# A change to a kernel

A Trainium2 kernel in Tile. Each change is traced through the code before it is run; then its result is given, and at the end why.

## The inputs

From the reference program:

~~~python
kernel_name = 'mk_conv_seq_d2_conv_nchw512_f4ee38'
~~~

The reference program's inputs, by name, type and shape:

~~~text
x: float32 [8, 512, 32, 32]
L0_conv_gn_weight: float32 [512]
L0_conv_gn_bias: float32 [512]
L0_conv_w_qkv: float32 [1536, 512]
L0_conv_b_qkv: float32 [1536]
L0_conv_w_proj: float32 [512, 512]
L0_conv_b_proj: float32 [512]
L1_conv_gamma: float32 [512]
L1_conv_beta: float32 [512]
L1_conv_q_w: float32 [512, 512]
L1_conv_q_b: float32 [512]
L1_conv_k_w: float32 [512, 512]
L1_conv_k_b: float32 [512]
L1_conv_v_w: float32 [512, 512]
L1_conv_v_b: float32 [512]
L1_conv_p_w: float32 [512, 512]
L1_conv_p_b: float32 [512]
~~~

## The kernel

This version passes the check below. Parts that the changes do not touch are left out, as marked.

~~~python
from contextlib import ExitStack
import concourse.bass as bass
import concourse.tile as tile
from concourse import mybir
from concourse.bass import ds, ts
from concourse.masks import make_identity
from concourse._compat import with_exitstack
F32 = mybir.dt.float32
I32 = mybir.dt.int32
AF = mybir.ActivationFunctionType
ALU = mybir.AluOpType
AX = mybir.AxisListType
P = 128
# ... lines 14 to 27 left out
):
    nc = tc.nc
    B, C, T = x.shape
# ... lines 31 to 49 left out
    def matmul(*args, **kw):
        tc.keep_in_program_order(nc.tensor.matmul(*args, **kw))
    def transpose(*args):
        tc.keep_in_program_order(nc.tensor.transpose(*args))
# ... lines 54 to 60 left out
    dram = ctx.enter_context(tc.tile_pool(name="dram", bufs=1, space=bass.MemoryType.DRAM))
    products = {n: dram.tile([C, C], F32, name=f"product_{n}") for n in "mz"}
    weights = {"q": w[0], "k": w[1], "v": w[2], "p": w[3], **products}
    class GroupNorm:
        def __init__(self, layer, uid, pinned=False):
# ... lines 66 to 68 left out
        def half_stats(self, c, half, xh):
            if self.st[c] is None:
                self.st[c] = small.tile([P, 2, 6], F32, tag="bnst", bufs=8, name=f"bnst_{self.uid}_{c}")
            stats = nc.vector.bn_stats(self.st[c][:, half, :], xh)
            if self.pinned:
                tc.keep_in_program_order(stats)
        def end_stats(self, c):
            nc.vector.bn_aggr(self.mv[:, c, :], self.st[c])
        def stats(self, c, xt):
            for i in range(2):
                self.half_stats(c, i, xt[:, ts(i, HT)])
# ... lines 80 to 103 left out
        def apply(self, engine, dst, src, c):
            s, b = self.s[:, c : c + 1], self.b[:, c : c + 1]
            if engine is nc.scalar:
                tc.keep_in_program_order(nc.scalar.activation(dst, src, AF.Identity, bias=b, scale=s))
            else:
                engine.tensor_scalar(dst, src, s, b, ALU.mult, ALU.add)
    def left_sums(lo, hi, s124, add, sub):
        n = len(lo)
        s1, s2, s4 = ([f(j) for j in range(n)] for f in s124)
        a11, a21, a12, a22 = [l[0] for l in lo], [l[1] for l in lo], [h[0] for h in hi], [h[1] for h in hi]
        steps = [lambda j=j: add(s1[j], a21[j], a22[j]) for j in range(n)]
        steps += [lambda j=j: sub(s2[j], s1[j], a11[j]) for j in range(n)]
        steps += [lambda j=j: sub(a21[j], a11[j], a21[j]) for j in range(n)]
        steps += [lambda j=j: sub(s4[j], a12[j], s2[j]) for j in range(n)]
        return {1: a11, 2: a12, 3: s4, 4: a22, 5: s1, 6: s2, 7: a21}, steps
    def right_sums(lo, hi, t124, sub):
# ... lines 120 to 122 left out
        steps = [lambda j=j: sub(t1[j], b12[j], b11[j]) for j in range(n)]
        steps += [lambda j=j: sub(t2[j], b22[j], t1[j]) for j in range(n)]
        steps += [lambda j=j: sub(b12[j], b22[j], b12[j]) for j in range(n)]
        steps += [lambda j=j: sub(t4[j], b21[j], t2[j]) for j in range(n)]
        return {1: b11, 2: b21, 3: b22, 4: t4, 5: t1, 6: t2, 7: b12}, steps
    def main_path(ctx):
        big = ctx.enter_context(tc.tile_pool(name="big", bufs=NBIG))
        wpool = ctx.enter_context(tc.tile_pool(name="wpool", bufs=3))
# ... lines 131 to 135 left out
        def big_tile(name, shape=(P, T)):
            return big.tile(list(shape), F32, tag="big", name=name)
        def pair_tile(name):
            return big_tile(name, (P, 2, HT))
# ... lines 140 to 143 left out
        def psum_pools(stage, bufs):
            finish()
            ps_stack.close()
            ps_pools[:] = [
                ps_stack.enter_context(
                    tc.tile_pool(name=f"ps_{stage}_{n}", bufs=bufs, space=bass.MemoryType.PSUM)
                ) for n in "abc"
            ]
        def load_x(b, c, what):
            t = big_tile(f"{what}_{b}_{c}")
            nc.sync.dma_start(t, x[b, c * P : (c + 1) * P, :])
            return t
        background = []
        def run_background(n):
            for _ in range(min(n, len(background))):
                background.pop(0)()
# ... lines 160 to 163 left out
        def wino(uid, mm, done, middle=(6, 2, 5, 7), hooks=(), after=(), back=2):
            hooks = list(hooks)
# ... lines 166 to 172 left out
            def step(p):
# ... lines 174 to 193 left out
                run_background(back)
                for f in hooks.pop(0) if hooks else ():
                    f()
            step(1)
            finish()
            for p in middle:
                step(p)
            tail.extend([lambda: step(4), lambda: step(3), *after])
        wdram = {n: dram.tile([P, 7, 2, C // 2], F32, name=f"sums_{n}") for n in weights}
        def weight_factors(t):
            return {p: t[:, ORDER.index(p), :, :] for p in range(1, 8)}
        def prepare(n):
            t = wpool.tile([P, 7, 2, C // 2], F32, tag="w", name=f"prepare_{n}")
            half = lambda kh, mh: weights[n][ts(kh, C // 2), ts(mh, C // 2)].rearrange("(k p) m -> p k m", p=P)
            f = weight_factors(t)
            for p, kh, mh in ((1, 0, 0), (7, 0, 1), (4, 1, 1), (2, 1, 0)):
                nc.sync.dma_start(f[p], half(kh, mh))
            _, steps = left_sums(
                [(f[1], f[7])], [(f[2], f[4])], (lambda j: f[5], lambda j: f[6], lambda j: f[3]),
                lambda *a: tc.keep_in_program_order(nc.vector.tensor_add(*a)),
                lambda *a: tc.keep_in_program_order(nc.vector.tensor_sub(*a)),
            )
# ... lines 216 to 227 stand in the diff
            ):
                tc.keep_in_program_order(nc.gpsimd.tensor_tensor(dst, x, y, op))
# ... lines 230 to 238 stand in the diff
            if uses:
                n = uses.pop(0)
                t = wpool.tile([P, 7 * C], F32, tag="w", name=f"w_{n[0]}_{len(uses)}")
                if isinstance(n, tuple):
                    t = t.rearrange("p (i j m) -> p i j m", i=4, j=7)
                    i = n[1]
                    t = t[:, : 4 - i]
                    nc.sync.dma_start(t, wdram2[n[0]][:, 4 * i : 4 + 3 * i])
                else:
                    t = t.rearrange("p (i k m) -> p i k m", i=7, k=2)
                    nc.sync.dma_start(t, wdram[n])
                loaded.append((n, t))
        def weight_part(n):
            name, t = loaded.pop(0)
            assert name == n
            return t
        def weight(n):
            return weight_factors(weight_part(n))
        def image_factors(h, uid, sub=nc.vector.tensor_sub):
            tiles = [pair_tile(f"t{i}_{uid}") for i in (1, 2, 4)]
            halves = lambda t: (t[:, :HT], t[:, HT:])
            return right_sums(
                [halves(t) for t in h[:2]], [halves(t) for t in h[2:]],
                [lambda j, t=t: t[:, j, :] for t in tiles], sub,
            )
        def by_channel(wf, hf, uid, done, **kw):
            def mm(p, i, ps, start):
                for k in range(2):
                    matmul(ps, wf[p][:, k, ts(i, P)], hf[p][k], start=start and k == 0, stop=k == 1, skip_group_check=True)
            wino(uid, mm, done, **kw)
        def by_token(wf, hf, name, **kw):
            out = [big_tile(f"{name}_{j}", (P, 2, C)) for j in range(NS // 2)]
            def mm(p, i, ps, start):
                for jj in range(2):
                    for k in range(2):
                        matmul(
                            ps[:, ts(jj, C // 2)], hf[p][k][:, ts(2 * i + jj, P)], wf[p][:, k, :],
                            start=start and (jj, k) == (0, 0), stop=(jj, k) == (1, 1), skip_group_check=True,
                        )
            def done(i, r, c, ps, u):
                dst = out[2 * c + i][:, :, ts(r, C // 2)]
                src = ps.rearrange("p (a b) -> p a b", a=2)
                if u is None:
                    nc.scalar.copy(dst, src)
                else:
                    nc.vector.tensor_add(dst, src, u.rearrange("p (a b) -> p a b", a=2))
            wino(name, mm, done, **kw)
            return out
        def biased(out, bias):
            def done(i, r, c, ps, u):
                oc = 2 * r + i
                dst = out[oc][:, ts(c, HT)]
                if u is None:
                    nc.scalar.activation(dst, ps, AF.Identity, bias=bias[:, oc : oc + 1])
                else:
                    nc.vector.scalar_tensor_tensor(dst, ps, bias[:, oc : oc + 1], u, ALU.add, ALU.add)
            return done
        def channel_tiles(name):
            return [big_tile(f"{name}_{c}") for c in range(KC)]
        def conv(wf, hf, bias, name, **kw):
            out = channel_tiles(name)
            by_channel(wf, hf, name, biased(out, bias), **kw)
            return out
        def inner_factors(hf, uid, pin=lambda ins: ins):
            f, steps = {}, []
            for p in ORDER:
                t = big_tile(f"inner{p}_{uid}", (P, 4, 2 * P))
                t1, t2, t3, t4 = (t[:, i, :] for i in range(4))
                b11, b12, b21, b22 = (hf[p][k][:, ts(i, 2 * P)] for k in range(2) for i in range(2))
                f[p] = {1: b11, 2: b21, 3: b22, 4: t4, 5: t1, 6: t2, 7: t3}
                def make(ops=((t1, b12, b11), (t2, b22, t1), (t3, b22, b12), (t4, b21, t2))):
                    for dst, x, y in ops:
                        pin(nc.gpsimd.tensor_tensor(dst, x, y, ALU.subtract))
                steps.append(make)
            return f, steps
        def query_factors(f, uid):
            t = big_tile(f"inner_{uid}", (P, 4, 2 * P))
            s1, s2, s3, s4 = (t[:, i, :] for i in range(4))
            a11, a21, a12, a22 = (f[k][:, ts(i, 2 * P)] for k in range(2) for i in range(2))
            for dst, x, y, op in (
                (s1, a21, a22, ALU.add), (s2, s1, a11, ALU.subtract), (s3, a11, a21, ALU.subtract),
                (s4, a12, s2, ALU.subtract),
            ):
                tc.keep_in_program_order(nc.gpsimd.tensor_tensor(dst, x, y, op))
            return {1: a11, 2: a12, 3: s4, 4: a22, 5: s1, 6: s2, 7: s3}
        def inner_steps(uid, parity, k, mm, add, y, x, extra, after7, final, early=()):
# ... lines 325 to 354 left out
                    extra(1, 1, True, False)
                elif j == 7:
                    mm(ps["b"], 7, False)
                    add(y(1, 1), ps["b"], [tmp["c5"]])
                    extra(1, 1, False, True)
                elif j == 3:
                    mm(ps["c"], 3, False)
                    add(y(0, 1), ps["c"], [tmp["u2"]])
                    extra(0, 1, False, True)
                elif j == 4:
                    mm(ps["b"], 4, False)
                    put(y(1, 0), "b", (1, 0))
                    extra(1, 0, True, True)
                run_background(1)
            step(1)
            finish()
            for g in early:
                g()
            for j in (6, 2, 5, 7):
                step(j)
            for g in after7:
# ... lines 376 to 382 stand in the diff
                if len(places) == 2 and places[0][0] == places[1][0] and places[0][1] < places[1][1]:
                    t = out[2 * places[0][0] + r].rearrange("p (c q n) -> p c q n", c=2, q=2)
                    return [t[:, :, cc, :]]
                return [
                    out[2 * i + r].rearrange("p (c q n) -> p c q n", c=2, q=2)[:, c : c + 1, cc, :] for i, c in places
                ]
            def add(dst, ps, x):
                n = max(len(dst), len(x))
                for i in range(n):
                    d = dst[i] if len(dst) == n else dst[0][:, i : i + 1, :]
                    psi = ps[:, i : i + 1, :] if n > 1 else ps
                    xi = x[i] if len(x) == n else x[0][:, i : i + 1, :]
                    if isinstance(d, tuple):
                        d, oc = d
                        nc.vector.scalar_tensor_tensor(d, psi, bias[:, oc : oc + 1], xi, ALU.add, ALU.add)
                    else:
                        nc.vector.tensor_add(d, psi, xi)
            def more(dst, x, y, r, cc):
                (d,), (x,), (y,) = (blocks([at], r, cc) for at in (dst, x, y))
                nc.gpsimd.tensor_tensor(d, x, y, ALU.add)
            def biased_half(i, c):
                if bias is not None:
                    for r in range(2):
                        oc = 2 * i + r
                        t = out[oc][:, ts(c, HT)]
                        tc.keep_in_program_order(nc.scalar.activation(t, t, AF.Identity, bias=bias[:, oc : oc + 1]))
            def pair(s, products, y, x, final):
                def written(r, cc):
                    to = blocks(y, r, cc)
                    if s < 3 or bias is None:
                        return to
                    return [(t, 2 * i + r) for t, (i, _) in zip(to, y)]
# ... lines 415 to 421 stand in the diff
                            more((0, 1), (0, 1), (1, 1), r, cc)
                        if done:
                            more((1, 1), (1, 0), (1, 1), r, cc)
                inner_steps(
                    f"{name}_{s}", s % 2, len(products), mm, add, written, x and (lambda *at: blocks(x, *at)),
                    extra, hooks.pop(0) if hooks else (), final,
                )
            weights2 = [weight_part((n, 0))]
            pair(0, (1, 5), [(1, 0), (1, 1)], None, [])
            pair(1, (2, 6), [(0, 0), (0, 1)], [(1, 0), (1, 0)], [load_weight, lambda: biased_half(0, 0)])
            weights2.append(weight_part((n, 1)))
            pair(2, (7,), [(1, 0)], [(0, 1)], [lambda: biased_half(1, 1)])
            pair(3, (3, 4), [(0, 1), (1, 0)], [(0, 1), (1, 0)], [load_weight, *after])
            return out
        def reciprocals(total, uid, across, queue=nc.sync):
            sums = acc_tile(f"sums_{uid}")[:, : 2 * P].rearrange("p (a b) -> p a b", a=2)
            for i in range(4):
                matmul(sums[ts(i, 32), :, :], ones[:, :32], total[:, :, ts(i, P)], start=True, stop=True)
            rc = rpool.tile([P, 2, P], F32, tag="rc", name=f"rc_{uid}")
            nc.vector.reciprocal(rc, sums)
            nc.vector.tensor_tensor(low_recs, low_recs, rc, ALU.min)
# ... lines 443 to 450 left out
            else:
                r = rpool.tile([P, HT], F32, tag="r", name=f"r_{uid}")
                for j in range(2):
                    row = rows[j : j + 1].rearrange("j i n -> j (i n)")
                    queue.dma_start(r[ts(j, 64), :], row.to_broadcast([64, HT]))
            return r
        def attention0(b, q, k, v, a, extra):
            n = 0
            for hp in range(KC):
                for tb in (0, 1) if hp < KC - 1 else (1, 0):
                    uid = f"0_{b}_{hp}_{tb}"
                    total = pair_tile(f"sum_{uid}")
                    es = []
                    for s in range(NS):
                        sc = ps_pools[(0, 2, 1)[n % 3]].tile([P, 2, HT], F32, tag="sc", name=f"sc_{uid}_{s}")
                        n += 1
                        for j in range(2):
                            matmul(
                                sc[:, j, :], k[hp][ts(j, 64), ts(s, P)], q[hp][ts(j, 64), ts(tb, HT)],
                                start=True, stop=True,
                            )
                        e = pair_tile(f"e_{uid}_{s}")
                        nc.scalar.activation(e, sc, AF.Exp, scale=(C // 8) ** -0.5)
                        if s == 1:
                            nc.vector.tensor_add(total, es[0], e)
                        elif s > 1:
                            nc.vector.tensor_add(total, total, e)
                        es.append(e)
                    for f in extra.pop(0) if extra else ():
                        f()
                    av = acc_tile(f"av_{uid}")
# ... lines 482 to 488 stand in the diff
                        f()
                    dst = a[hp][:, ts(tb, HT)]
                    nc.scalar.copy(dst, av)
                    last = (hp, tb) == (KC - 1, 0)
                    r = reciprocals(total, uid, False, nc.scalar if last else nc.sync)
                    if not last:
                        nc.gpsimd.tensor_tensor(dst, dst, r, ALU.mult)
                    else:
                        scaled = lambda dst=dst, r=r: tc.keep_in_program_order(nc.vector.tensor_mul(dst, dst, r))
            assert not extra
            return scaled
        def scores1(f, gf, gsteps, first, uid, stats):
            scale = C**-0.5
            e = {(c, cc, r): pair_tile(f"e_{uid}_{c}{cc}{r}") for r in range(2) for c in range(2) for cc in range(2)}
            total = pair_tile(f"sum_{uid}")
            parts = [pair_tile(f"sum{r}_{uid}") for r in range(2)]
            g2 = {1: first}
            def factors(p):
                g2[p] = query_factors(gf[p], f"{p}_{uid}")
            def blocks(at, r, cc):
                return [e[at[1], cc, at[0]][:, :, ts(r, 2 * P)]]
            def add(dst, ps, x):
                nc.vector.tensor_add(dst[0], ps, x[0])
            def more(dst, x, y, r, cc):
                tc.keep_in_program_order(
# ... lines 514 to 518 left out
            def add_up(r, c):
                on = lambda dst, x, y: lambda: tc.keep_in_program_order(nc.gpsimd.tensor_tensor(dst, x, y, ALU.add))
# ... lines 521 to 526 left out
            def product(s, p, y, x, before, small, after7=(), final=()):
                def mm(ps, j, start):
                    for i in range(2):
                        matmul(
                            ps[:, i, :], f[p][j][:, ts(i, P)], g2[p][j], start=start and i == 0, stop=True, skip_group_check=True
# ... lines 532 to 537 left out
                inner_steps(
                    f"{uid}_{s}", s % 2, 2, mm, add, lambda *at: blocks(y, *at), x and (lambda *at: blocks(x, *at)),
                    extra, after7, final, [lambda: background.extend(small), *(lambda q=q: factors(q) for q in before)],
                )
            product(0, 1, (1, 0), None, [2], stats[:3] + gsteps[:2])
            product(1, 2, (0, 0), (1, 0), [5], gsteps[2:4], (), [lambda: exps(0, 0)])
            product(2, 5, (1, 1), None, [6, 4], gsteps[4:] + stats[3:5])
            product(3, 6, (1, 0), (1, 0), [7, 3], [])
            product(4, 7, (1, 0), (1, 0), [], stats[5:7])
            product(5, 3, (0, 1), (0, 1), [], stats[7:10] + add_up(0, 0), [lambda: exps(1, 1)], [lambda: exps(0, 1)])
            product(
                6, 4, (1, 0), (1, 0), [], stats[10:] + add_up(1, 1) + add_up(0, 1), (),
                [lambda: exps(1, 0), lambda: background.extend(add_up(1, 0) + steps)],
# ... lines 551 to 553 left out
            fs, steps = right_sums(
# ... lines 555 to 558 left out
            return total, {p: [x[:, i, :] for x in fs[p] for i in range(2)] for p in fs}
        def values1(b, zf, ef, r, xt, uid, hooks):
            def mm(p, i, ps, start):
                for k in range(4):
                    matmul(
                        ps, zf[p][k // 2][:, k % 2, ts(i, P)], ef[p][k], start=start and k == 0, stop=k == 3, skip_group_check=True
                    )
            def done(i, row, c, ps, u):
# ... lines 567 to 573 left out
                xh = xt[oc][:, ts(c, HT)]
                nc.vector.scalar_tensor_tensor(xh, o, obias[1][:, oc : oc + 1], xh, ALU.add, ALU.add)
                nc.sync.dma_start(out[b, oc * P : (oc + 1) * P, ts(c, HT)], xh)
            wino(f"av_{uid}", mm, done, middle=(2, 5, 6, 7), hooks=hooks, back=4)
        def raw(n, i):
            ts_ = [pair_tile(f"raw{n}_{h}") for h in range(2)]
            for kc in range(KC):
                nc.sync.dma_start(ts_[kc // 2][:, kc % 2, :], w[i, ts(kc, P), :])
# ... lines 582 to 587 left out
        def natural(wt, nm, banks):
# ... lines 589 to 591 left out
            for kc in range(KC):
                for o in range(KC):
                    transpose(pt[o][:, ts(kc, P)], wt[kc][:, ts(o, P)], ident)
            spread(lambda o, copy: tc.keep_in_program_order(copy(t[o], pt[o])), KC)
            return t
        def product(lhs, rhs, nm, hooks=()):
            hooks = dict(hooks)
            ts_ = [pair_tile(f"prod{nm}_{h}") for h in range(2)]
            for ic in range(KC):
                ps = ps_tile("a", f"ps_w{nm}_{ic}")
                for kc in range(KC):
                    matmul(ps, lhs[kc][:, ts(ic, P)], rhs[kc], start=(kc == 0), stop=(kc == KC - 1))
                    if ic * KC + kc in hooks:
                        hooks[ic * KC + kc]()
                nc.scalar.copy(ts_[ic // 2][:, ic % 2, :], ps)
                if ic % 2:
                    nc.sync.dma_start(
                        products[nm][ts(ic // 2, C // 2), :].rearrange("(kc p) o -> p kc o", p=P), ts_[ic // 2]
                    )
        def bias_products(lhs):
            n = len(lhs)
            ps = acc_tile("ps_bias")
            for kc in range(KC):
                for i, (m, vec) in enumerate(lhs):
                    matmul(ps[32 * i : 32 * i + 1, :], pcol(vec, kc), m[kc], start=(kc == 0), stop=(kc == KC - 1))
            row = big_tile("bias_rows")
            rows = dram.tile([n, C], F32, name="bias_rows_dram")
# ... lines 619 to 625 left out
        def prologue():
            raw_k = raw("k", 5)
            raw_q = raw("q", 4)
            h0 = [load_x(0, c, "h0") for c in range(KC)]
            first = {n: prepare(n) for n in "vqk"}
            wk = natural(raw_k, "k", ("a", "b"))
            wq = natural(raw_q, "q", ("c", "acc"))
            norm = GroupNorm(0, "0_0", pinned=True)
            for c in range(KC):
                norm.stats(c, h0[c])
            hf, steps = image_factors(h0, "h0_0")
            def normed():
                norm.affine(acc_tile("gvar_0_0")[:, :KC])
                for c in range(KC):
                    norm.apply(nc.scalar if c % 2 else nc.gpsimd, h0[c], h0[c], c)
            product(
                wq, wk, "m", {6: lambda: norm.group_mean(acc_tile("gmean_0_0")[:, :KC]), 9: normed},
            )
            raw_v = raw("v", 6)
            raw_p = raw("p", 7)
            for f in first["v"][1]:
                f()
            background.extend(steps)
            for n in "qk":
                background.extend(first[n][1])
# ... lines 651 to 657 stand in the diff
            q = conv(weight_factors(first["q"][0]), hf, pcols("bq0"), "q0_0")
            keep2("q", first["q"][0])
            keep2("k", first["k"][0])
            t, steps = prepare("m")
            k = conv(weight_factors(first["k"][0]), hf, pcols("bk0"), "k0_0", hooks=[[], [], [], [], steps])
            finish()
            keep2("m", t)
            raw_p0 = raw("p0", 3)
            wv = natural(raw_v, "v", "bc")
            norm1.group_mean(acc_tile("gmean_0_1")[:, :KC])
            product(wv, raw_p, "z")
            norm1.affine(acc_tile("gvar_0_1")[:, :KC])
            bias = bias_products([(wk, "bq1"), (raw_p, "bv1"), (raw_p0, "bv0")])
            later = []
            for n in "pz":
                t, steps = prepare(n)
                later.append(steps)
                later.append([lambda n=n, t=t: keep(n, t), load_weight])
            later.append([
                lambda: tc.keep_in_program_order(nc.vector.tensor_copy(ubias, bias[0])),
                lambda: tc.keep_in_program_order(nc.vector.tensor_add(obias[1], bias[1], pcols("bp1"))),
# ... lines 679 to 685 stand in the diff
        def load_again(b, c, what):
            t = big_tile(f"{what}_{b}_{c}")
            nc.sync.dma_start(t, spills[b][c])
            return t
        def all_background():
            run_background(len(background))
        def begun(load, norm, b, what):
            t = [None] * KC
            def start(c):
                t[c] = load(b, c, what)
            return (
# ... lines 697 to 702 stand in the diff
            def residual(i, r, c, ps, u):
                oc = 2 * r + i
                xh = xt[oc][:, ts(c, HT)]
                tc.keep_in_program_order(
                    nc.vector.scalar_tensor_tensor(xh, ps, obias[0][:, oc : oc + 1], xh, ALU.add, ALU.add)
                )
                if (r, c) == (1, 1):
                    rest.append(lambda: tc.keep_in_program_order(nc.vector.tensor_add(xh, xh, u)))
                elif u is not None:
                    nc.vector.tensor_add(xh, xh, u)
                stats.append(lambda: norm.half_stats(oc, c, xh))
                if c == 1 - r:
                    stats.append(lambda: norm.end_stats(oc))
            def add_rest():
                for f in rest:
                    f()
            def store():
                spills[b] = spool.tile([KC, P, T], F32, tag="spill", name=f"spill_{b}")
                for c in range(KC):
                    nc.sync.dma_start(spills[b][c], xt[c])
            by_channel(
                weight("p"), af, f"p_{b}", residual, middle=(5, 6, 7, 2), hooks=[[], [], hooks, [], [add_rest]],
                after=[load_weight, store],
            )
            return norm, stats
        def norm_hooks(norm, uid):
            return [
# ... lines 730 to 745 stand in the diff
                mean.append(lambda: norm.group_mean(acc_tile(f"gmean_0_{b + 1}")[:, :KC]))
                affine.append(lambda: norm.affine(acc_tile(f"gvar_0_{b + 1}")[:, :KC]))
            if hooks:
                k = conv2("k", f, None, f"k0_{b}", hooks)
                q = conv2("q", f, pcols("bq0"), f"q0_{b}", [[all_background], mean, affine])
            else:
                k = conv2("k", f, None, f"k0_{b}", [[all_background, *mean], [], [], affine])
                q = conv2("q", f, pcols("bq0"), f"q0_{b}")
            return q, k
        def layer1_scores(b, inner):
            g = conv2("m", inner, ubias, f"g1_{b}")
            stiles = [pair_tile(f"sg{i}_{b}") for i in (1, 2, 4)]
            halves = lambda t: (t[:, :HT], t[:, HT:])
            gf, gsteps = left_sums(
                [halves(t) for t in g[:2]], [halves(t) for t in g[2:]],
                [lambda j, t=t: t[:, j, :] for t in stiles], nc.vector.tensor_add, nc.vector.tensor_sub,
            )
            return gf, gsteps
        def layer1_rest(b, inner, gf, gsteps, stats, hooks, ahead):
            first = query_factors(gf[1], f"1_1_{b}")
            total, ef = scores1(inner, gf, gsteps, first, f"1_{b}", stats)
            state = {}
            def sums():
                state["r"] = reciprocals(total, f"1_{b}", True)
            z = by_token(
                weight("z"), hf, f"z1_{b}", hooks=[*hooks, [sums]], back=3,
                after=[load_weight, lambda: background.extend(zsteps)],
            )
            all_background()
            xt = [load_again(b, c, "x") for c in range(KC)]
            stiles = [big_tile(f"sz{i}_{b}", (P, 2, 2, C // 2)) for i in (1, 2, 4)]
# ... lines 777 to 781 left out
            values1(b, zf, ef, state["r"], xt, f"1_{b}", ahead)
        for b in range(B):
            extra = [[] for _ in range(2 * 2 * KC)]
            for i, fs in enumerate(later):
                extra[i] += fs
            later = []
            h, loads, applies = [], [], []
            if b > 0:
                h, loads, applies = begun(load_again, norm1, b - 1, "h1")
            elif B > 1:
                h, loads, applies = begun(load_x, norm0, 1, "h0")
            for f in loads:
                f()
            for i, f in enumerate(applies):
                extra[2 * i + 1].append(f)
            a = channel_tiles(f"a0_{b}")
            here = lambda *t: tc.keep_in_program_order(nc.vector.tensor_sub(*t))
            af, steps = image_factors(a, f"a_{b}", here)
            if b > 0:
                hf, t = image_factors(h, f"h1_{b - 1}", here)
                for i, fs in enumerate((t[:1], t[1:2], (t[2], t[4]), (t[6], t[3]), (t[5], t[7]), steps[:2], steps[2:4])):
# ... lines 803 to 841 stand in the diff
                all_background()
                norm1, stats = projection(0, af, xt)
                finish()
                background.extend(stats)
                for f in sum(norm_hooks(norm1, "1_0"), []):
                    f()
                h, loads, applies = begun(load_again, norm1, 0, "h1")
                for f in loads + applies:
                    f()
        hf, steps = image_factors(h, f"h1_{B - 1}")
        inner, sums2 = inner_factors(hf, f"h1_{B - 1}")
        for f in steps + sums2:
            f()
        gf, gsteps = layer1_scores(B - 1, inner)
        layer1_rest(B - 1, inner, gf, gsteps, [], [[]] * 4, ())
        finish()
        good = small.tile([P, 2], F32, tag="good", name="good")
        for i, (t, op, limit, within) in enumerate(
            ((low_recs, ALU.min, RECIPROCALS_MIN, ALU.is_ge), (all_recs, ALU.add, RECIPROCALS_MAX, ALU.is_le))
        ):
            extreme = small.tile([P, 1], F32, tag="extreme", name=f"extreme{i}")
# ... lines 863 to 866 left out
        ps = acc_tile("ps_good")
        matmul(ps[0:1, 0:1], both, ones[:, 0:1], start=True, stop=True)
        nc.vector.tensor_scalar(flag, ps[0:1, 0:1], -1.0, float(P), ALU.mult, ALU.add)
    def general_path(b, ctx):
        imgs = ctx.enter_context(tc.tile_pool(name="gimg", bufs=1))
# ... lines 872 to 875 left out
        wpool = ctx.enter_context(tc.tile_pool(name="gw", bufs=2))
        def weight(n):
            t = wpool.tile([P, KC, C], F32, tag="w", name=f"g_w_{n}")
            nc.sync.dma_start(t, weights[n].rearrange("(kc p) o -> p kc o", p=P))
            return t
        def acc_tile(name):
            return ps_acc.tile([P, HT], F32, tag="acc", name=name)
        def normed(layer, xt):
            norm = GroupNorm(layer, f"general_{layer}")
            for c in range(KC):
                norm.stats(c, xt[c])
            norm.group_mean(acc_tile(f"g_gmean_{layer}")[:, :KC])
            norm.affine(acc_tile(f"g_gvar_{layer}")[:, :KC])
            h = [imgs.tile([P, T], F32, tag=f"h{c}", name=f"g_h{layer}_{c}") for c in range(KC)]
            for c in range(KC):
                norm.apply(nc.vector, h[c], xt[c], c)
            return h
        def by_channel(wt, h, biases, name):
            t = [qkpool.tile([P, T], F32, tag=f"{name}{oc}", name=f"g_{name}_{oc}") for oc in range(KC)]
            for oc in range(KC):
                for th in range(2):
                    ps = acc_tile(f"g_ps_{name}_{oc}_{th}")
                    for kc in range(KC):
                        nc.tensor.matmul(
                            ps, wt[:, kc, ts(oc, P)], h[kc][:, ts(th, HT)], start=(kc == 0), stop=(kc == KC - 1)
                        )
                    nc.vector.tensor_scalar(t[oc][:, ts(th, HT)], ps, biases[:, oc : oc + 1], None, ALU.add)
            return t
        def by_token(wt, h, name):
            t = qkpool.tile([P, NS, C], F32, tag="v", name=f"g_{name}")
            for s in range(NS):
                ps = acc_tile(f"g_ps_{name}_{s}")
                for kc in range(KC):
                    nc.tensor.matmul(ps, h[kc][:, ts(s, P)], wt[:, kc, :], start=(kc == 0), stop=(kc == KC - 1))
                nc.vector.tensor_copy(t[:, s, :], ps)
            return t
        def softmax_transposed(score, scale, uid):
            sc = ps_sc.tile([P, T], F32, tag="sc", name=f"g_sc_{uid}")
            for sh in range(2):
                score(sc[:, ts(sh, HT)], sh)
# ... lines 916 to 921 left out
            nc.scalar.activation(e, sc, AF.Exp, bias=ntop, scale=scale, accum_out=rsum)
# ... lines 923 to 926 left out
            for g in range(NS // 4):
                pt = acc_tile(f"g_tr_{uid}_{g}")
                for j in range(4):
                    nc.tensor.transpose(pt[:, ts(j, P)], e[:, ts(4 * g + j, P)], ident)
                nc.vector.tensor_copy(eT[:, ts(g, 4), :], pt.rearrange("p (a b) -> p a b", a=4))
            return eT
        xt = [imgs.tile([P, T], F32, tag=f"x{c}", name=f"g_x_{c}") for c in range(KC)]
        for c in range(KC):
            nc.sync.dma_start(xt[c], x[ds(b, 1), c * P : (c + 1) * P, :].rearrange("b p t -> (b p) t"))
        h = normed(0, xt)
        q = by_channel(weight("q"), h, pcols("bq0"), "q")
        k = by_channel(weight("k"), h, pcols("bk0"), "k")
        v = by_token(weight("v"), h, "v0")
        a = [qkpool.tile([P, T], F32, tag=f"a{c}", name=f"g_a_{c}") for c in range(KC)]
        for hp in range(KC):
            for t in range(NS):
                ps = acc_tile(f"g_av0_{hp}_{t}")
                for j in range(2):
                    rows = slice(j * 64, (j + 1) * 64)
                    def score(dst, sh, rows=rows):
                        nc.tensor.matmul(dst, q[hp][rows, ts(t, P)], k[hp][rows, ts(sh, HT)], start=True, stop=True)
                    eT = softmax_transposed(score, (C // 8) ** -0.5, f"0_{hp}_{t}_{j}")
                    for s in range(NS):
                        nc.tensor.matmul(
                            ps[rows, :P], v[:, s, hp * P + j * 64 : hp * P + (j + 1) * 64], eT[:, s, :],
                            start=(s == 0), stop=(s == NS - 1),
                        )
                nc.vector.tensor_copy(a[hp][:, ts(t, P)], ps[:, :P])
        wp = weight("p")
        for oc in range(KC):
            for th in range(2):
                ps = acc_tile(f"g_ps_p_{oc}_{th}")
                for kc in range(KC):
                    nc.tensor.matmul(
                        ps, wp[:, kc, ts(oc, P)], a[kc][:, ts(th, HT)], start=(kc == 0), stop=(kc == KC - 1)
                    )
                xh = xt[oc][:, ts(th, HT)]
                nc.vector.scalar_tensor_tensor(xh, ps, obias[0][:, oc : oc + 1], xh, ALU.add, ALU.add)
        h = normed(1, xt)
        g = by_channel(weight("m"), h, ubias, "q")
        z = by_token(weight("z"), h, "z1")
        for t in range(NS):
            def score(dst, sh):
                for kc in range(KC):
                    nc.tensor.matmul(
                        dst, g[kc][:, ts(t, P)], h[kc][:, ts(sh, HT)], start=(kc == 0), stop=(kc == KC - 1)
                    )
            eT = softmax_transposed(score, C**-0.5, f"1_{t}")
            for c in range(KC):
                ps = acc_tile(f"g_av1_{t}_{c}")
                for s in range(NS):
                    nc.tensor.matmul(
                        ps[:, :P], z[:, s, ts(c, P)], eT[:, s, :], start=(s == 0), stop=(s == NS - 1)
                    )
                xq = xt[c][:, ts(t, P)]
                nc.vector.scalar_tensor_tensor(xq, ps[:, :P], obias[1][:, c : c + 1], xq, ALU.add, ALU.add)
        for c in range(KC):
            nc.sync.dma_start(out[ds(b, 1), c * P : (c + 1) * P, :].rearrange("b p t -> (b p) t"), xt[c])
# ... lines 985 to 988 left out
    with tc.If(failed > 0):
        with tc.For_i(0, B, 1) as b, ExitStack() as general_ctx:
            general_path(b, general_ctx)
def kernel(**inputs):
# ... lines 993 to 996 left out
    B, C, H, W = x.shape
# ... lines 998 to 1009 left out
    for i, n in enumerate((C // 32, C // 8)):
        for g in range(P // n):
            gmat[i, g * n : (g + 1) * n, g * n : (g + 1) * n] = 1.0 / n
    arrays = {
        "in_x": np.ascontiguousarray(x.reshape(B, C, H * W)),
# ... lines 1015 to 1019 left out
    args = [nc.dram_tensor(n, a.shape, mybir.dt.from_np(a.dtype), kind="ExternalInput").ap() for n, a in arrays.items()]
    args.append(nc.dram_tensor("out", (B, C, H * W), F32, kind="ExternalOutput").ap())
# ... lines 1022 to 1024 left out
    return np.asarray(r.results[0]["out"]).reshape(B, C, H, W)
~~~

## The check

Each version is built for the chip and then run in the instruction-level simulator with its race detector on. The run must end, and the outputs must be finite and agree with the reference within bounds. A version can fail by a data race, a semaphore race, a deadlock, NaN or inf, wrong values, a read of memory that it has not written, or a refusal by the build. The simulator fills memory that was never written with NaN and refuses most reads of bytes that still belong to an earlier tile. Tile gives a tile its slot at its first write; tiles of one tag take their slots in the order in which the code first writes them, while other ready work may be reordered; a deadlock over slots is found when the kernel is built. The race detector takes semaphore waits and drains, with what follows from them, as order. Queue order serves between TensorE's matmuls and transposes, except in the row-tile case below; on another engine it does not order a compute instruction's write after an earlier compute instruction's read, whatever the distance. It also counts as data races, when nothing orders them, two engines on one PSUM bank and 32-partition quadrant, reads included; two matmuls from different row tiles of one tiling mode into one bank and quadrant; and two Pool instructions in which different Q7 cores both read or both write the same 16 partitions, the cores being counted from each operand's start partition. A wait on an engine's compute instruction covers its earlier compute instructions. Most reads of SBUF or PSUM bytes last written under another tensor's name are refused, padding included.

## Change 1, to the kernel above

~~~diff
--- before.py
+++ after.py
@@ -216,12 +216,12 @@
             return t, steps
         def keep(n, t):
             nc.sync.dma_start(wdram[n], t)
-        wdram2 = {n: dram.tile([P, 7, 7, P], F32, name=f"sums2_{n}") for n in "qkm"}
+        wdram2 = {n: dram.tile([P, 7, 7, P], F32, name=f"sums2_{n}") for n in "qkmv"}
         def keep2(n, t):
-            u = wpool.tile([P, 4, 7, P], F32, tag="w", name=f"prepare2_{n}")
+            u = [big_tile(f"prepare2_{n}_{i}", (P, 7, P)) for i in range(4)]
             quarter = lambda k, i: t[:, :, k, ts(i, P)]
             a11, a21, a12, a22 = quarter(0, 0), quarter(0, 1), quarter(1, 0), quarter(1, 1)
-            s1, s2, s3, s4 = (u[:, i, :, :] for i in range(4))
+            s1, s2, s3, s4 = u
             for dst, x, y, op in (
                 (s1, a21, a22, ALU.add), (s2, s1, a11, ALU.subtract), (s3, a11, a21, ALU.subtract),
                 (s4, a12, s2, ALU.subtract),
@@ -230,9 +230,10 @@
             for j, f in enumerate((a11, a12, s4, a22, s1, s2, s3)):
                 nc.sync.dma_start(wdram2[n][:, :, j, :], f)
         twice = {n: [(n, 0), (n, 1)] for n in wdram2}
-        uses = ["v", "p", *twice["k"], *twice["q"]] if B > 1 else ["p"]
+        layer0 = [*twice["v"], *twice["k"], *twice["q"]]
+        uses = ["p", *layer0] if B > 1 else ["p"]
         for b in range(1, B):
-            uses += ["p", *twice["m"], "z"] + (["v", *twice["k"], *twice["q"]] if b + 1 < B else [])
+            uses += ["p", *twice["m"], "z"] + (layer0 if b + 1 < B else [])
         uses += [*twice["m"], "z"]
         loaded = []
         def load_weight():
@@ -376,7 +377,7 @@
                 g()
             tail.extend([lambda: step(3), lambda: step(4)])
             tail.extend(final)
-        def conv2(n, f, bias, name, hooks=(), after=()):
+        def conv2(n, f, bias, name, hooks=(), after=(), by_tokens=False):
             out = channel_tiles(name)
             hooks = list(hooks)
             def blocks(places, r, cc):
@@ -415,7 +416,15 @@
                 w = weights2[s // 2][:, (0, 2, 0, 1)[s] :]
                 def mm(ps, j, start):
                     for i, p in enumerate(products):
-                        matmul(ps[:, i, :], w[:, i, j - 1, :], f[p][j], start=start and i == 0, stop=True, skip_group_check=True)
+                        wt = w[:, i, j - 1, :]
+                        if not by_tokens:
+                            matmul(ps[:, i, :], wt, f[p][j], start=start and i == 0, stop=True, skip_group_check=True)
+                            continue
+                        for h in range(2):
+                            matmul(
+                                ps[:, i, ts(h, P)], f[p][j][:, ts(h, P)], wt,
+                                start=start and (i, h) == (0, 0), stop=True, skip_group_check=True,
+                            )
                 def extra(r, cc, read, done):
                     if products == (7,):
                         if read:
@@ -482,7 +491,7 @@
                     for s in range(NS):
                         for j in range(2):
                             matmul(
-                                av[ts(j, 64), :], v[s // 2][:, s % 2, hp * P + j * 64 : hp * P + (j + 1) * 64],
+                                av[ts(j, 64), :], v(s, 2 * hp + j),
                                 es[s][:, j, :], start=(s == 0), stop=(s == NS - 1),
                             )
                     for f in extra.pop(0) if extra else ():
@@ -651,7 +660,7 @@
             v = by_token(weight_factors(first["v"][0]), hf, "v0_0", middle=(2, 5, 6, 7), back=4)
             finish()
             run_background(len(background))
-            keep("v", first["v"][0])
+            keep2("v", first["v"][0])
             x1 = [load_x(1, c, "x1") for c in range(KC)] if B > 1 else []
             norm1 = GroupNorm(0, "0_1")
             background.extend(lambda c=c: norm1.stats(c, x1[c]) for c in range(len(x1)))
@@ -679,7 +688,7 @@
                 lambda: tc.keep_in_program_order(nc.vector.tensor_add(obias[0], bias[2], pcols("bp0"))),
                 load_weight,
             ])
-            return v, q, k, norm1, later
+            return lambda s, head: v[s // 2][:, s % 2, ts(head, 64)], q, k, norm1, later
         psum_pools("first", 2)
         v, q, k, norm0, later = prologue()
         spills = {}
@@ -697,6 +706,19 @@
                 t, [lambda c=c: start(c) for c in range(KC)],
                 [lambda c=c: norm.apply(nc.scalar, t[c], t[c], c) for c in range(KC)],
             )
+        def factors_ahead(h, loads, applies, uid):
+            made, hooks = {}, [[] for _ in range(5)]
+            def begin():
+                for f in loads:
+                    f()
+                hf, t = image_factors(h, uid)
+                made["inner"], inner = inner_factors(hf, uid)
+                hooks[1] += applies[:1]
+                hooks[2] += [applies[1], inner[0], *t[:2]]
+                hooks[3] += [*applies[2:], inner[1], *t[2:4]]
+                hooks[4] += [*inner[2:4], lambda: background.extend([*t[4:6], *inner[4:6], *t[6:], inner[6]])]
+            hooks[0].append(begin)
+            return hooks, made
         def projection(b, af, xt, hooks=()):
             norm = GroupNorm(1, f"1_{b}", pinned=b > 0)
             stats, rest = [], []
@@ -730,16 +752,14 @@
                 [], [all_background], [lambda: norm.group_mean(acc_tile(f"gmean_{uid}")[:, :KC])],
                 [lambda: norm.affine(acc_tile(f"gvar_{uid}")[:, :KC])],
             ]
-        def values(b, hf, hooks=()):
-            inner, steps = inner_factors(hf, f"h0_{b}")
-            background.extend(steps)
+        def values(b, f, hooks=()):
             norm = None
             if b + 1 < B:
                 norm = GroupNorm(0, f"0_{b + 1}")
                 for c in range(KC):
                     background.append(lambda c=c: norm.stats(c, load_x(b + 1, c, "ahead")))
-            v = by_token(weight("v"), hf, f"v0_{b}", middle=(2, 5, 6, 7), hooks=hooks, back=4, after=[load_weight])
-            return v, inner, norm
+            v = conv2("v", f, None, f"v0_{b}", hooks, by_tokens=True)
+            return lambda s, head: v[head // 2][:, s * P + head % 2 * 64 : s * P + head % 2 * 64 + 64], norm
         def keys_and_queries(b, f, norm, hooks):
             mean, affine = [], []
             if norm:
@@ -803,39 +823,38 @@
                     extra[2 * i + 3] += fs
             elif B > 1:
                 hf, t = image_factors(h, "h0_1", here)
-                for i, fs in enumerate((t[:2], (t[2], t[4]), (t[6], t[3]), (t[5], t[7]))):
+                for i, fs in enumerate((t[:2], (t[2], t[4]), (t[6], t[3]), (t[5], t[7], *steps[:2]), steps[2:4])):
                     extra[2 * i + 7] += fs
             psum_pools(f"attention_{b}", 1)
             scaled = attention0(b, q, k, v, a, extra)
-            if b > 0:
+            if B > 1:
                 for f in steps[4:7]:
                     f()
             psum_pools(f"products_{b}", 2)
             xt = [load_x(b, c, "x") for c in range(KC)]
-            if b > 0:
-                inner, sums2 = inner_factors(hf, f"h1_{b - 1}", tc.keep_in_program_order)
+            if B > 1:
+                inner, sums2 = inner_factors(hf, f"h1_{b - 1}" if b > 0 else "h0_1", tc.keep_in_program_order)
                 for f in sums2:
                     f()
                 norm1, stats = projection(b, af, xt, [scaled, steps[7]])
+            if b > 0:
                 gf, gsteps = layer1_scores(b - 1, inner)
                 _, _, mean, affine = norm_hooks(norm1, f"1_{b}")
                 if b + 1 < B:
                     h, loads, applies = begun(load_x, norm0, b + 1, "h0")
+                    ahead, made = factors_ahead(h, loads, applies, f"h0_{b + 1}")
                 else:
                     h, loads, applies = begun(load_again, norm1, b, "h1")
-                ahead = [loads, *([f] for f in applies)]
+                    ahead = [loads, *([f] for f in applies)]
                 layer1_rest(b - 1, inner, gf, gsteps, stats, [[], mean, [], affine], ahead)
                 if b + 1 < B:
-                    hf, steps = image_factors(h, f"h0_{b + 1}")
-                    background.extend(steps)
-                    v, f, norm0 = values(b + 1, hf)
-                    q, k = keys_and_queries(b + 1, f, norm0, ())
+                    v, norm0 = values(b + 1, made["inner"])
+                    q, k = keys_and_queries(b + 1, made["inner"], norm0, ())
             elif B > 1:
-                v, f, norm0 = values(1, hf, [[], [], [], [], [*steps[:7], scaled, steps[7]]])
-                norm1, stats = projection(0, af, xt)
+                v, norm0 = values(1, inner)
                 hooks = norm_hooks(norm1, "1_0")
                 hooks[0].append(lambda: background.extend(stats))
-                q, k = keys_and_queries(1, f, norm0, hooks)
+                q, k = keys_and_queries(1, inner, norm0, hooks)
             else:
                 for f in (*steps[:7], scaled, steps[7]):
                     f()
~~~

### Trace

1. Hunks in order.
 - `wdram2` gains "v". `keep2` takes four "big" tiles of (P, 7, P) in place of one "w" tile.
 - `uses` is reordered: "p" first, then v, k, q as two parts each.
 - `conv2` gains `by_tokens`, which swaps the operands and splits each 256-wide PSUM row into two 128-wide matmuls.
 - `attention0` calls `v(s, 2 * hp + j)`.
 - The prologue uses `keep2("v")` and returns a lambda.
 - `factors_ahead` is new and fills hook lists inside `values1`.
 - `values` uses `conv2` on the inner factors.
 - The main loop moves `projection(0)` ahead of `values(1)`, moves `steps[:4]` into `extra`, and builds `inner` before the projection for b = 0 too.

2. `keep2` shapes. `quarter` is `t[:, :, k, ts(i, P)]`, so [128, 7, 128]. Each new tile is [128, 7, 128], 3584 bytes per partition, inside a big slot of (P, T) = 4096 bytes (T = 2·HT, and HT is 512 since one fp32 bank holds [P, HT]). The sources s1..s4 are written by Pool before the DMAs `wdram2[n][:, :, j, :]` read them. The in-place weight steps of "v" come before, since `first["v"][1]` ran in the prologue. Shapes and writers agree.

3. Does the first weight load read an unwritten DRAM tile? `later` handles "p" first: prepare, then `keep(n, t), load_weight`. With the new `uses`, the first load is "p", from `wdram["p"]`, which that same `keep` has just stored. The second load comes after `keep("z")` and takes ("v", 0), stored by `keep2("v")` in the prologue. The third takes ("v", 1). The old order started with "v", so "p" moving first is the sensitive case, and the order of `"pz"` settles it.

4. Do the `assert name == n` checks hold? For b = 0, projection pops "p", `values(1)` pops v0 and v1, then keys and queries pop k0, k1, q0, q1. For b = 1, the order is "p", m0, m1, "z", then `layer0` if b + 1 < B. That is the `uses` order. Is the list ever short at a pop? Loaded starts as p, v0, v1. `weight("p")` leaves v0, v1. `conv2` pops v0 at once; the projection's `load_weight` in the tail adds k0; v1 is popped before pair 1's `load_weight` adds k1, and pair 3 adds q0. Each conv2 pops two and loads two, projection pops one and loads one. Three "w" slots suffice, as each load enters after its slot's last reader was written.

5. `by_tokens` arithmetic. The stationary operand is `f[p][j][:, ts(h, P)]`, [128 channels, 128 tokens]; the moving one is `wt`, [128, 128]; the output is tokens by output channels, in `ps[:, i, ts(h, P)]`. `blocks` puts ps at `out[2*i + r]`, viewed as "p (c q n)", so column is c·512 + cc·256 + h·128 + channel. Token block is s = 4c + 2cc + h, so the column is s·128 + channel. The reader takes `v[head // 2][:, s * P + head % 2 * 64 : ... + 64]`. For head 5, s = 3: tile 2, columns 448 to 512, which is channel 2·128 + 64 = 320 = 5·64. First case head 0, s = 0 gives columns 0 to 64; last, head 7, s = 7, gives tile 3, 960 to 1024. The block recombination is linear and treats all of n alike, so the layout change commutes with it.

6. PSUM flags. ps is [P, 2, 256] fp32, one bank. `start and (i, h) == (0, 0)` clears the bits of the whole bank on all four quadrants, as the Trainium skill's PSUM page describes. The three other matmuls find clear bits at disjoint columns and overwrite; later calls with start False accumulate. With two `start` flags the h = 1 write would have wiped h = 0's bits, but the condition permits only one. All use 128 rows, so no row tiles differ.

7. Attention hooks for b = 0. `extra` has 16 entries; the new indices are 7, 9, 11, 13, 15, all inside. Steps 0 and 1 (t1 = b12 − b11 on a[0], a[1]) run at entry 13, in hp = 3, first tb. Those tiles are finished. Steps 2 and 3 read the right halves of a[2], a[3] at entry 15. For hp = 3 the order is tb 1 then tb 0, so a[3]'s right half was scaled in the preceding round. Steps 4 to 6 need right halves and a[2]'s left half, all written. Step 7 needs a[3]'s left half, and `[scaled, steps[7]]` keeps that order. The projection's hook list places it after product 6, before product 2 (b21) and product 4. Product 7 uses b12, made by steps 4 and 5.

8. `inner` for b = 0: all eight `t` steps are emitted by entry 13, and applies by entry 7, in which `applies[3]` is appended before `t[:2]`. So hf is complete. The name "h0_1" is right and used once.

9. Deferred statistics. `background.extend(stats)` runs in the first hook of conv2 "k", after the whole v conv. The projection's tail ran in v's first `finish()`, so `stats` is full. `[all_background]`, mean and affine follow in later hooks. xt stays live through v: hf 7, inner 7, xt 4, v 4, plus one or two loads ahead. The old order held hf, inner, v, af and xt, about 29 tiles, so the new peak is lower here.

10. `factors_ahead`. `wino` does `hooks = list(hooks)`, a shallow copy, so do additions by `begin` reach it? `hooks[1] += ...` extends the same inner list in place; the copy sees it. `begin` fills h before `image_factors(h, uid)`. Order per hook: apply 0; apply 1, inner[0] (b11), t[0], t[1]; applies 2 and 3, inner[1] (t1), t[2], t[3]; inner[2] (b21), inner[3] (t2); background t4, t5, inner[4] (b12), inner[5] (b22), t6, t7, inner[6] (t4). This supposes `ORDER` is 1, 5, 2, 6, 7, 3, 4, which conv2's pair order over the stored weights implies. Each sum follows its inputs.

11. Are the seven background items emitted before pairs 2 and 3 read them? Pair 0 reads only products 1 and 5. Its step(1) runs one item, and `finish()` runs `values1`'s steps 4 and 3 with back = 4 each, up to eight. All seven are emitted before pair 1, and the four norm items stand behind them.

12. Slots. `values1` now also holds t1, t2 and four inner tiles besides z factors, exponent factors, xt and h. NBIG and part of `values1` are left out, so no total can be formed. These Pool operations are unpinned, and the printed matmuls of `values1` do not read them; factors and z tiles free as products pass. In the prologue, the four `prepare2` tiles free after their DMAs, which need no later tile. No cycle is seen.

13. Weighing: indexing, weight order and flags all agree. Numerics gain one more level of the scheme for v, already used for q and k. The riskiest new access is the first load of `uses`, closed by `for n in "pz"` with `keep(n, t), load_weight`. The remaining doubt is a slot deadlock over "big" in `values1` or the prologue. The forecast is a pass.

Verdict before the run: it passes the check (chance of passing: 79 in 100).

### Result

The version passed the check. It also gave the right result on a Trainium2 chip.

## Why change 1 passed

A near version deadlocked:

~~~text
DeadlockException: Deadlock detected!
Tile prepare2_v_403 (needed by I-404, InstTensorTensor from kernel.py::229) is waiting for a slot of tag 'w' of pool 'wpool' (bufs=3); all of that tag's slots are held by prepare_k_154, prepare_q_149, prepare_v_144.
If the tiles on a line above must be live at the same time, raise bufs= for their tag or give some of them another tag.
  line 1041, in kernel: with tile.TileContext(nc) as tc:
~~~

From that version to this one:

~~~diff
--- before.py
+++ after.py
@@ -219,8 +219,8 @@
         wdram2 = {n: dram.tile([P, 7, 7, P], F32, name=f"sums2_{n}") for n in "qkmv"}
         def keep2(n, t):
-            u = wpool.tile([P, 4, 7, P], F32, tag="w", name=f"prepare2_{n}")
+            u = [big_tile(f"prepare2_{n}_{i}", (P, 7, P)) for i in range(4)]
             quarter = lambda k, i: t[:, :, k, ts(i, P)]
             a11, a21, a12, a22 = quarter(0, 0), quarter(0, 1), quarter(1, 0), quarter(1, 1)
-            s1, s2, s3, s4 = (u[:, i, :, :] for i in range(4))
+            s1, s2, s3, s4 = u
             for dst, x, y, op in (
                 (s1, a21, a22, ALU.add), (s2, s1, a11, ALU.subtract), (s3, a11, a21, ALU.subtract),
~~~

The change could most easily have broken at `keep2("v", first["v"][0])`. `first = {n: prepare(n) for n in "vqk"}` fills all three slots of tag "w". `keep2` reads `t` to make its sums, so v's slot cannot be freed first. The q and k tiles are still needed by the later `conv(weight_factors(first["q"][0]), ...)` and its k counterpart, and, what holds their slots for good, by `keep2("q", ...)` and `keep2("k", ...)`, whose Pool operations `keep_in_program_order` puts behind those of `keep2("v", ...)`. `u = [big_tile(f"prepare2_{n}_{i}", (P, 7, P)) for i in range(4)]` keeps it right, because the sums no longer ask for a "w" slot. Each takes 3584 bytes of a 4096-byte "big" slot.

The near version differs only there. Its `u = wpool.tile(...)` asks for a fourth slot, and the message says exactly that: `prepare2_v_403` waits on tag 'w' with bufs=3, held by `prepare_k_154`, `prepare_q_149` and `prepare_v_144`.

In the kernel before the change, `keep("v", ...)` only stored the tile and allocated nothing. That let v's slot go before `keep2("q", ...)` asked for one. The rule, a slot for each live tile of a tag, comes from the message together with the code.

The trace in hindsight. Step 2 recounted the new tiles correctly, and step 12 noted that the `prepare2` tiles free after their DMAs. Neither asked why they had left "w". Step 4 said "Three "w" slots suffice" for the load and pop sequence, without counting the prologue, where v, q and k already fill all three. Step 13 named the first weight load as the riskiest access; the near run points to `keep2("v")` instead. Steps 10 and 12 rested on left-out lines: `ORDER`, `NBIG` and parts of `values1`. The passing run settles the open doubt about a "big" slot deadlock in the prologue and in `values1`.

To carry over. When a plain store of a tile becomes a step that computes from it into a new tile of the same tag, count the tag's live tiles at that call, the source included, against `bufs`.
